# Byte-packed adjacency mask, per-group broadcast of the row term, and value scaling moved to GpSimd

A Trainium2 kernel in raw Bass, reviewed for correctness before it was run.

## The reference

~~~python
import numpy as np
import jax
import jax.numpy as jnp
def _softmax(x, axis=-1):
    return jax.nn.softmax(x, axis=axis)
def _gelu(x):
    return jax.nn.gelu(x, approximate=True)
def _silu(x):
    return jax.nn.silu(x)
def _sigmoid(x):
    return jax.nn.sigmoid(x)
def _layernorm(x, axis=-1, eps=1e-05):
    m = jnp.mean(x, axis=axis, keepdims=True)
    v = jnp.var(x, axis=axis, keepdims=True)
    return (x - m) / jnp.sqrt(v + eps)
def _scatter_add(tgt, idx, src, axis=0):
    return tgt.at[idx].add(src)
def _segment_sum(src, seg, n):
    return jax.ops.segment_sum(src, seg, n)
kernel_name = 'mk_adj_resnorm_d1_adj_r2_d9d0b1'
def setup_inputs(seed: int=0):
    np.random.seed(seed)
    _w = jnp.asarray
    def _rec_inputs():
        import jax
        import jax.numpy as jnp
        _gk = jax.random.key(seed)
        x = -0.0005207 + 1.001 * jax.random.normal(jax.random.fold_in(_gk, 1), (8192, 128), jnp.float32)
        _a = jax.random.bernoulli(jax.random.fold_in(_gk, 2), 0.000488281, (8192, 8192))
        _a = jnp.logical_or(_a, jnp.swapaxes(_a, -1, -2))
        _a = jnp.logical_or(_a, jnp.eye(8192, dtype=bool))
        _af = _a.astype(jnp.float32)
        adj = _af
        return (x, adj)
    x, adj = _rec_inputs()
    def _L0_gnn_setup():
        import jax, jax.numpy as jnp
        import numpy as np
        NEG_INF = -9000000000000000.0
        NEG_SLOPE = 0.2
        key = jax.random.key(seed)
        k1, k2, k3, k4 = jax.random.split(key, 4)
        N, d_in, d_out = (4096, 128, 128)
        x = jax.random.normal(k1, (N, d_in), dtype=jnp.float32)
        adj = jax.random.randint(k2, (N, N), 0, 2).astype(jnp.float32)
        W = jax.random.normal(k3, (d_in, d_out), dtype=jnp.float32) * (1.0 / np.sqrt(d_in))
        a = jax.random.normal(k4, (2 * d_out,), dtype=jnp.float32) * (1.0 / np.sqrt(2 * d_out))
        return {'x': x, 'adj': adj, 'W': W, 'a': a}
    _L0_gnn_all = _L0_gnn_setup()
    _L0_gnn_in = {k: v for k, v in _L0_gnn_all.items() if k in ('W', 'a')}
    del _L0_gnn_all
    return {'x': x, 'adj': adj, 'L0_gnn_W': _L0_gnn_in['W'], 'L0_gnn_a': _L0_gnn_in['a']}
def reference(x, adj, L0_gnn_W, L0_gnn_a):
    import jax
    import jax.numpy as jnp
    def _L0_gnn_ref(x, adj, W, a):
        import jax, jax.numpy as jnp
        import numpy as np
        NEG_INF = -9000000000000000.0
        NEG_SLOPE = 0.2
        d_out = W.shape[1]
        Wh = x @ W
        e_src = Wh @ a[:d_out]
        e_dst = Wh @ a[d_out:]
        e = jax.nn.leaky_relu(e_src[:, None] + e_dst[None, :], NEG_SLOPE)
        N = Wh.shape[0]
        mask = (adj > 0) | jnp.eye(N, dtype=bool)
        e = jnp.where(mask, e, NEG_INF)
        alpha = jax.nn.softmax(e, axis=1)
        h = alpha @ Wh
        return h
    x = _layernorm(x + _L0_gnn_ref(x, adj, L0_gnn_W, L0_gnn_a), axis=-1)
    return x
_drawn_inputs = setup_inputs
def setup_inputs(seed=0):
    import zlib
    import numpy as np
    out = dict(_drawn_inputs(seed))
    spreads = {}
    factors = {}
    for name, (base, spread) in spreads.items():
        noise = np.random.default_rng([zlib.crc32(name.encode()), seed]).standard_normal(out[name].shape)
        drawn = base * np.exp(spread * noise) if base else spread * noise
        out[name] = jnp.asarray(drawn.astype(out[name].dtype))
    for name, factor in factors.items():
        out[name] = (out[name] * factor).astype(out[name].dtype)
    return out
~~~

## The kernel before

This version passed the check below.

~~~python
import concourse.bass as bass
from concourse import mybir
from contextlib import ExitStack
def gat_resnorm_kernel(nc: bass.Bass, x_dram: bass.AP, adj_dram: bass.AP, w_dram: bass.AP, a_dram: bass.AP,
                       out_dram: bass.AP):
    fp32 = mybir.dt.float32
    bf16 = mybir.dt.bfloat16
    i32 = mybir.dt.int32
    ALU = mybir.AluOpType
    ACT = mybir.ActivationFunctionType
    AX = mybir.AxisListType
    P = 128
    N, D = x_dram.shape
    SLOPE = 0.2
    EPS = 1e-5
    RT = N // P
    G = 4
    GR = G * P
    NG = RT // G
    CH = 1024
    CT = CH // P
    NC = N // CH
    PAIR = 2 * CT
    NP = NC // 2
    AR = 4
    MR = 2
    PK = 2
    TR = 4
    PR = 4
    LEAD = TR - 1
    BC = CT // PK
    XR = 4
    DE = D + 1
    RQ = 4
    x_tiles = x_dram.rearrange("(g p a) d -> p g a d", p=P, a=G)
    out_tiles = out_dram.rearrange("(g p a) d -> p g a d", p=P, a=G)
    adj_tiles = adj_dram.rearrange("(g p a) j -> p g a j", p=P, a=G)
    ctx = ExitStack()
    with ctx:
        def sb(name, shape, dt):
            return ctx.enter_context(nc.sbuf_tensor(name, shape, dt))
        def sem(name):
            return ctx.enter_context(nc.semaphore(name))
        adj_sb = sb("adj_sb", [P, AR, G, CH], fp32)
        mask_sb = sb("mask_sb", [P, MR, G, CH], bf16)
        rho = sb("rho", [P, N], fp32)
        whv = sb("whv", [P, RT, D + 2], fp32)
        pt = sb("pt", [P, PR, GR], fp32)
        x_in_sb = sb("x_in_sb", [P, XR, G, D], fp32)
        x_res = sb("x_res", [P, G, D], fp32)
        xt = sb("xt", [P, 2, GR], fp32)
        w_ext = sb("w_ext", [P, D + 2], fp32)
        wt = sb("wt", [P, D], fp32)
        a_sb = sb("a_sb", [P, 2], fp32)
        wsrc_rep = sb("wsrc_rep", [P, P], fp32)
        ident = sb("ident", [P, P], fp32)
        st = sb("st", [P, 2, RT], fp32)
        tmax_p = sb("tmax_p", [P, 1], fp32)
        tmax = sb("tmax", [P, 1], fp32)
        shift8 = sb("shift8", [P, 1], fp32)
        shift2 = sb("shift2", [P, 1], fp32)
        q = sb("q", [P, RT], fp32)
        v = sb("v", [P, RT], fp32)
        rho_col = sb("rho_col", [P, RT], fp32)
        diag = sb("diag", [P, NG, G, 1], fp32)
        top = sb("top", [P, RT], fp32)
        self_num = sb("self_num", [P, RT], fp32)
        num = sb("num", [P, G, DE], fp32)
        rden = sb("rden", [P, G], fp32)
        y = sb("y", [P, G, D], fp32)
        stats = sb("stats", [P, G, 6], fp32)
        mv = sb("mv", [P, G, 2], fp32)
        eps_sb = sb("eps_sb", [P, 1], fp32)
        std = sb("std", [P, G], fp32)
        rstd = sb("rstd", [P, G], fp32)
        o_sb = sb("o_sb", [P, G, D], fp32)
        tr = [ctx.enter_context(nc.psum_tensor(f"tr{k}", [P, 512], fp32)) for k in range(TR)]
        acc = [ctx.enter_context(nc.psum_tensor(f"acc{a}", [P, 512], fp32)) for a in range(G)]
        tr_mask = [[t[:, :].bitcast(bf16).rearrange("p (i h) -> p i h", h=PK)[:, :, h] for h in range(PK)] for t in tr]
        x_in = [sem(f"x_in{k}") for k in range(XR)]
        w_in = sem("w_in")
        a_in = sem("a_in")
        diag_in = sem("diag_in")
        x_res_in = sem("x_res_in")
        adj_in = [sem(f"adj_in{k}") for k in range(AR)]
        zeroed = sem("zeroed")
        ident_ready = sem("ident_ready")
        consts_ready = sem("consts_ready")
        wt_psum = sem("wt_psum")
        wt_ready = sem("wt_ready")
        wa_psum = sem("wa_psum")
        wa_ready = sem("wa_ready")
        wext_ready = sem("wext_ready")
        xt_psum = sem("xt_psum")
        xt_ready = sem("xt_ready")
        wh_psum = sem("wh_psum")
        srow_psum = sem("srow_psum")
        srow_ready = sem("srow_ready")
        st_ready = sem("st_ready")
        tmaxp_ready = sem("tmaxp_ready")
        tmax_ready = sem("tmax_ready")
        shift_ready = sem("shift_ready")
        qv_ready = sem("qv_ready")
        rhocol_exp = sem("rhocol_exp")
        rho_exp = sem("rho_exp")
        self_step = sem("self_step")
        ones_ready = sem("ones_ready")
        rho_ready = sem("rho_ready")
        whv_ready = sem("whv_ready")
        mask_ready = sem("mask_ready")
        tr_ready = sem("tr_ready")
        pt_ready = sem("pt_ready")
        pt_used = sem("pt_used")
        acc_ready = sem("acc_ready")
        acc_taken = sem("acc_taken")
        rden_ready = sem("rden_ready")
        y_ready = sem("y_ready")
        stats_ready = sem("stats_ready")
        var_ready = sem("var_ready")
        std_ready = sem("std_ready")
        rstd_ready = sem("rstd_ready")
        o_ready = sem("o_ready")
        o_out = sem("o_out")
        block = ctx.enter_context(nc.Block())
        @block.sync
        def _(sp):
            def load_x(g, k):
                sp.dma_start(x_in_sb[:, k, :, :], x_tiles[:, bass.ds(g + k, 1), :, :]).then_inc(x_in[k], 16)
            def load_adj(g, c):
                sp.dma_start(adj_sb[:, c % AR, :, :],
                             adj_tiles[:, bass.ds(g, 1), :, c * CH:(c + 1) * CH]).then_inc(adj_in[c % AR], 16)
            for k in range(XR):
                load_x(0, k)
            with sp.Fori(1, NG // XR) as b:
                for k in range(XR):
                    sp.wait_ge(xt_psum, b * XR + (k - XR + 1))
                    load_x(b * XR, k)
            def load_residual(g):
                sp.dma_start(x_res[:, :, :], x_tiles[:, bass.ds(g, 1), :, :]).then_inc(x_res_in, 16)
            def store(g):
                sp.wait_ge(o_ready, g + 1)
                sp.dma_start(out_tiles[:, bass.ds(g, 1), :, :], o_sb[:, :, :]).then_inc(o_out, 16)
                sp.wait_ge(o_out, g * 16 + 16)
            for c in range(NC):
                if c >= AR:
                    sp.wait_ge(mask_ready, c - AR + 1)
                load_adj(0, c)
            load_residual(0)
            with sp.Fori(1, NG) as g:
                for c in range(NC):
                    sp.wait_ge(mask_ready, g * NC + (c - AR + 1))
                    load_adj(g, c)
                store(g - 1)
                load_residual(g)
            store(NG - 1)
        @block.gpsimd
        def _(pool):
            nc.gpsimd.memset(ident[:, :], 0.0).then_inc(zeroed, 1)
            pool.wait_ge(zeroed, 1)
            nc.gpsimd.affine_select(out=ident[:, :], in_=ident[:, :], compare_op=ALU.not_equal, fill=1.0, base=0,
                                    pattern=[[-1, P]], channel_multiplier=1).then_inc(ident_ready, 1)
            with nc.allow_non_contiguous_dma(reason="the diagonal of adj"):
                for a in range(G):
                    pool.dma_start(diag[:, :, a, :],
                                   bass.AP(tensor=adj_dram.tensor, offset=a * (N + 1),
                                           ap=[[G * (N + 1), P], [GR * (N + 1), NG], [1, 1]])).then_inc(diag_in, 16)
            pool.wait_ge(tmaxp_ready, 1)
            nc.gpsimd.partition_all_reduce(tmax[:, :], tmax_p[:, :], P,
                                           bass.bass_isa.ReduceOp.max).then_inc(tmax_ready, 1)
        @block.scalar
        def _(act):
            act.dma_start(w_ext[:, 0:D], w_dram).then_inc(w_in, 16)
            with nc.allow_non_contiguous_dma(reason="a_src and a_dst as columns"):
                act.dma_start(a_sb[:, :], a_dram.rearrange("(k p) -> p k", p=P)).then_inc(a_in, 16)
            act.wait_ge(wt_psum, 1)
            nc.scalar.copy(wt[:, :], tr[0][:, 0:D]).then_inc(wt_ready, 1)
            def copy_xt(g, k):
                act.wait_ge(xt_psum, g + (k + 1))
                if not isinstance(g, int) or k >= 2:
                    act.wait_ge(srow_psum, g + (k - 1))
                nc.scalar.copy(xt[:, k % 2, :], tr[k % 2][:, :]).then_inc(xt_ready, 1)
            def copy_srow(g, k):
                act.wait_ge(srow_psum, g + (k + 1))
                nc.scalar.copy(rho[:, bass.ds(g * GR + k * GR, GR)], tr[2 + k % 2][:, :]).then_inc(srow_ready, 1)
            copy_xt(0, 0)
            copy_xt(0, 1)
            with act.Fori(0, NG // 2 - 1) as b:
                for k in range(2):
                    copy_srow(b * 2, k)
                    copy_xt(b * 2, k + 2)
            copy_srow(NG - 2, 0)
            copy_srow(NG - 2, 1)
            act.wait_ge(shift_ready, 1)
            act.wait_ge(st_ready, 1)
            nc.scalar.activation(q[:, :], st[:, 1, :], ACT.Exp, bias=shift8[:, :], scale=1.0 - SLOPE)
            nc.scalar.activation(v[:, :], st[:, 1, :], ACT.Exp, bias=shift2[:, :], scale=SLOPE).then_inc(qv_ready, 1)
            act.wait_ge(srow_ready, NG)
            for k in range(RQ):
                r = slice(k * N // RQ, (k + 1) * N // RQ)
                nc.scalar.activation(rho[:, r], rho[:, r], ACT.Exp, bias=shift8[:, :],
                                     scale=-(1.0 - SLOPE)).then_inc(rho_exp, 1)
            nc.scalar.activation(rho_col[:, :], st[:, 0, :], ACT.Exp, bias=shift8[:, :],
                                 scale=-(1.0 - SLOPE)).then_inc(rhocol_exp, 1)
            def mask(g, c, first):
                act.wait_ge(adj_in[c % AR], g * (16 * NC // AR) + 16 * (c // AR + 1))
                if not (first and c < MR):
                    act.wait_ge(tr_ready, g * (NC * BC) + (c - MR + 1) * BC)
                nc.scalar.activation(mask_sb[:, c % MR, :, :], adj_sb[:, c % AR, :, :].bitcast(i32),
                                     ACT.Relu).then_inc(mask_ready, 1)
            def std_of(g):
                act.wait_ge(var_ready, g + 1)
                nc.scalar.activation(std[:, :], mv[:, :, 1], ACT.Sqrt, bias=eps_sb[:, :]).then_inc(std_ready, 1)
            act.wait_ge(consts_ready, 1)
            for c in range(NC):
                mask(0, c, True)
            with act.Fori(1, NG) as g:
                for c in range(NC):
                    mask(g, c, False)
                    if c == 2:
                        std_of(g - 1)
            std_of(NG - 1)
        @block.vector
        def _(dve):
            nc.vector.memset(eps_sb[:, :], EPS).then_inc(consts_ready, 1)
            dve.wait_ge(w_in, 16)
            dve.wait_ge(wa_psum, 1)
            nc.vector.tensor_copy(w_ext[:, D:D + 2], acc[0][:, 0:2]).then_inc(wa_ready, 1)
            dve.wait_ge(wa_ready, 1)
            nc.vector.tensor_copy(wsrc_rep[:, :], w_ext[:, D:D + 1].broadcast_to([P, P])).then_inc(wext_ready, 1)
            with dve.Fori(0, NG) as g:
                for a in range(G):
                    dve.wait_ge(wh_psum, g * G + (a + 1))
                    nc.vector.tensor_copy(whv[:, bass.ds(g * G + a, 1), :].rearrange("p t d -> p (t d)"),
                                          acc[a][:, 0:D + 2]).then_inc(acc_taken, 1)
            dve.wait_ge(acc_taken, RT)
            nc.vector.reduce_max(tmax_p[:, :], whv[:, :, D + 1], AX.X).then_inc(tmaxp_ready, 1)
            nc.vector.tensor_copy(st[:, :, :], whv[:, :, D:D + 2].rearrange("p t k -> p k t")).then_inc(st_ready, 1)
            dve.wait_ge(st_ready, 1)
            nc.vector.memset(whv[:, :, D:D + 1], 1.0).then_inc(ones_ready, 1)
            dve.wait_ge(tmax_ready, 1)
            nc.vector.tensor_scalar(shift8[:, :], tmax[:, :], -(1.0 - SLOPE), None, ALU.mult)
            nc.vector.tensor_scalar(shift2[:, :], tmax[:, :], -SLOPE, None, ALU.mult).then_inc(shift_ready, 1)
            dve.wait_ge(qv_ready, 1)
            dve.wait_ge(ones_ready, 1)
            nc.vector.tensor_tensor(whv[:, :, 0:DE], whv[:, :, 0:DE], v[:, :].unsqueeze(2).broadcast_to([P, RT, DE]),
                                    ALU.mult).then_inc(whv_ready, 1)
            for k in range(RQ):
                dve.wait_ge(rho_exp, k + 1)
                r = slice(k * N // RQ, (k + 1) * N // RQ)
                nc.vector.tensor_scalar(rho[:, r], rho[:, r], 1.0, None, ALU.min).then_inc(rho_ready, 1)
            dve.wait_ge(rhocol_exp, 1)
            nc.vector.tensor_scalar(rho_col[:, :], rho_col[:, :], 1.0, None, ALU.min).then_inc(self_step, 1)
            dve.wait_ge(self_step, 1)
            nc.vector.tensor_tensor(top[:, :], rho_col[:, :], q[:, :], ALU.max).then_inc(self_step, 1)
            dve.wait_ge(self_step, 2)
            dve.wait_ge(diag_in, 16 * G)
            nc.vector.scalar_tensor_tensor(out=self_num[:, :], in0=diag.rearrange("p g a o -> p (g a o)"), scalar=0.0, in1=top[:, :],
                                           op0=ALU.is_le, op1=ALU.mult).then_inc(self_step, 1)
            dve.wait_ge(self_step, 3)
            dve.wait_ge(rho_ready, RQ)
            def numerators(g, p, k, first):
                n = g * RT + p * PAIR + k
                if k % PK == 0:
                    dve.wait_ge(tr_ready, g * (NC * BC) + p * (2 * BC) + (k // PK + 1))
                if not (first and k < PR):
                    dve.wait_ge(pt_used, n - (PR - 1))
                nc.vector.scalar_tensor_tensor(
                    out=pt[:, k % PR, :], in0=rho[:, bass.ds(g * GR, GR)], scalar=q[:, bass.ds(p * PAIR + k, 1)],
                    in1=tr_mask[k // PK % TR][k % PK], op0=ALU.max, op1=ALU.min).then_inc(pt_ready, 1)
            def take_sums(g):
                for a in range(G):
                    dve.wait_ge(acc_ready, g * G + (a + 1))
                    nc.vector.scalar_tensor_tensor(
                        out=num[:, a, :], in0=whv[:, bass.ds(g * G + a, 1), 0:DE].rearrange("p t d -> p (t d)"),
                        scalar=self_num[:, bass.ds(g * G + a, 1)], in1=acc[a][:, 0:DE],
                        op0=ALU.mult, op1=ALU.add).then_inc(acc_taken, 1)
            def invert_denominators(g):
                dve.wait_ge(acc_taken, g * G + (RT + G))
                nc.vector.reciprocal(rden[:, :], num[:, :, D]).then_inc(rden_ready, 1)
            def add_residual(g):
                dve.wait_ge(rden_ready, g + 1)
                dve.wait_ge(x_res_in, g * 16 + 16)
                for a in range(G):
                    nc.vector.scalar_tensor_tensor(out=y[:, a, :], in0=num[:, a, 0:D], scalar=rden[:, a:a + 1],
                                                   in1=x_res[:, a, :], op0=ALU.mult, op1=ALU.add).then_inc(y_ready, 1)
            def row_stats(g):
                for a in range(G):
                    dve.wait_ge(y_ready, g * G + (a + 1))
                    last = nc.vector.bn_stats(stats[:, a, :], y[:, a, :])
                last.then_inc(stats_ready, 1)
            def row_variances():
                for a in range(G):
                    last = nc.vector.bn_aggr(mv[:, a, :], stats[:, a, :])
                last.then_inc(var_ready, 1)
            def invert_std(g):
                dve.wait_ge(std_ready, g + 1)
                nc.vector.reciprocal(rstd[:, :], std[:, :]).then_inc(rstd_ready, 1)
            def normalise(g):
                dve.wait_ge(rstd_ready, g + 1)
                dve.wait_ge(var_ready, g + 1)
                for a in range(G):
                    last = nc.vector.tensor_scalar(o_sb[:, a, :], y[:, a, :], mv[:, a, 0:1], rstd[:, a:a + 1],
                                                   ALU.subtract, ALU.mult)
                last.then_inc(o_ready, 1)
            def pair(g, p, first):
                for k in range(PAIR):
                    numerators(g, p, k, first)
            pair(0, 0, True)
            with dve.Fori(1, NP) as p:
                pair(0, p, False)
            with dve.Fori(1, NG) as g:
                for k in range(PAIR):
                    if k == 8:
                        dve.wait_ge(stats_ready, g)
                    numerators(g, 0, k, False)
                    if k == 2:
                        take_sums(g - 1)
                    elif k == 3:
                        invert_denominators(g - 1)
                    elif k == 4:
                        add_residual(g - 1)
                    elif k == 6:
                        row_stats(g - 1)
                    elif k == 8:
                        row_variances()
                    elif k == PAIR - 2:
                        invert_std(g - 1)
                    elif k == PAIR - 1:
                        normalise(g - 1)
                with dve.Fori(1, NP) as p:
                    pair(g, p, False)
            take_sums(NG - 1)
            invert_denominators(NG - 1)
            add_residual(NG - 1)
            row_stats(NG - 1)
            dve.wait_ge(stats_ready, NG)
            row_variances()
            invert_std(NG - 1)
            normalise(NG - 1)
        @block.tensor
        def _(pe):
            pe.wait_ge(ident_ready, 1)
            pe.wait_ge(w_in, 16)
            nc.tensor.transpose(tr[0][:, 0:D], w_ext[:, 0:D], ident[:, :]).then_inc(wt_psum, 1)
            pe.wait_ge(wt_ready, 1)
            pe.wait_ge(a_in, 16)
            nc.tensor.matmul(acc[0][:, 0:2], wt[:, :], a_sb[:, :], start=True, stop=True).then_inc(wa_psum, 1)
            pe.wait_ge(wext_ready, 1)
            def transpose_x(b, k, first=False):
                g = b * XR
                pe.wait_ge(x_in[k % XR], b * 16 + 16 * (k // XR + 1))
                if not (first and k < 2):
                    pe.wait_ge(xt_ready, g + (k - 1))
                for a in range(G):
                    last = nc.tensor.transpose(tr[k % 2][:, a * P:(a + 1) * P], x_in_sb[:, k % XR, a, :], ident[:, :])
                last.then_inc(xt_psum, 1)
            def project_x(b, k, first=False):
                g = b * XR
                pe.wait_ge(xt_ready, g + (k + 1))
                for a in range(G):
                    if not (first and k == 0):
                        pe.wait_ge(acc_taken, (g + (k - 1)) * G + (a + 1))
                    nc.tensor.matmul(acc[a][:, 0:D + 2], xt[:, k % 2, a * P:(a + 1) * P], w_ext[:, :],
                                     start=True, stop=True).then_inc(wh_psum, 1)
                if not (first and k < 2):
                    pe.wait_ge(srow_ready, g + (k - 1))
                nc.tensor.matmul(tr[2 + k % 2][:, :], wsrc_rep[:, :], xt[:, k % 2, :],
                                 start=True, stop=True).then_inc(srow_psum, 1)
            NB = NG // XR
            transpose_x(0, 0, True)
            for k in range(XR):
                transpose_x(0, k + 1, True)
                project_x(0, k, True)
            with pe.Fori(1, NB - 1) as b:
                for k in range(XR):
                    transpose_x(b, k + 1)
                    project_x(b, k)
            for k in range(XR):
                if k + 1 < XR:
                    transpose_x(NB - 1, k + 1)
                project_x(NB - 1, k)
            def transpose_mask(g, p, m):
                if m % BC == 0:
                    pe.wait_ge(mask_ready, g * NC + p * 2 + (m // BC + 1))
                words = mask_sb[:, m // BC % MR, :, :].bitcast(fp32).rearrange(
                    "p a (c w r) -> p a c r w", w=P, r=G // PK)[:, :, m % BC // (G // PK), m % (G // PK), :]
                for a in range(G):
                    last = nc.tensor.transpose(tr[m % TR][:, a * P:(a + 1) * P], words[:, a, :], ident[:, :])
                last.then_inc(tr_ready, 1)
            def pair(g, p, first, last, final):
                for k in range(PAIR):
                    n = g * RT + p * PAIR + k
                    m = k // PK + LEAD
                    if k % PK == 0 and (m < 2 * BC or not final):
                        transpose_mask(g, p, m)
                    pe.wait_ge(pt_ready, n + 1)
                    for a in range(G):
                        if first and k == 0:
                            pe.wait_ge(acc_taken, (g - 1) * G + (RT + a + 1))
                        mm = nc.tensor.matmul(
                            acc[a][:, 0:DE], pt[:, k % PR, a * P:(a + 1) * P],
                            whv[:, bass.ds(p * PAIR + k, 1), 0:DE].rearrange("p t d -> p (t d)"),
                            start=first and k == 0, stop=last and k == PAIR - 1)
                        if last and k == PAIR - 1:
                            mm.then_inc(acc_ready, 1)
                        elif a == G - 1:
                            mm.then_inc(pt_used, 1)
                    if last and k == PAIR - 1:
                        pe.wait_ge(acc_ready, (g + 1) * G)
                        pe.sem_inc(pt_used, 1)
            pe.wait_ge(xt_ready, NG)
            pe.wait_ge(srow_ready, NG)
            for m in range(LEAD):
                transpose_mask(0, 0, m)
            pe.wait_ge(whv_ready, 1)
            with pe.Fori(0, NG - 1) as g:
                pair(g, 0, True, False, False)
                with pe.Fori(1, NP - 1) as p:
                    pair(g, p, False, False, False)
                pair(g, NP - 1, False, True, False)
            pair(NG - 1, 0, True, False, False)
            with pe.Fori(1, NP - 1) as p:
                pair(NG - 1, p, False, False, False)
            pair(NG - 1, NP - 1, False, True, True)
_INS = ["x", "adj", "L0_gnn_W", "L0_gnn_a"]
_OUTS = [((8192, 128), "float32")]
def kernel(**inputs):
    import numpy as _np
    import concourse.bacc as _bacc
    from concourse import mybir as _mybir
    from concourse.bass_utils import run_bass_kernel_spmd as _run
    nc = _bacc.Bacc("TRN2", target_bir_lowering=False, num_devices=1)
    arrays, args = {}, []
    for name in _INS:
        a = _np.ascontiguousarray(inputs[name])
        arrays[f"in_{name}_dram"] = a
        args.append(nc.dram_tensor(f"in_{name}_dram", a.shape, _mybir.dt.from_np(a.dtype), kind="ExternalInput").ap())
    for i, (shape, dtype) in enumerate(_OUTS):
        dt = _mybir.dt.from_np(_np.dtype(dtype))
        args.append(nc.dram_tensor(f"out_{i}_dram", shape, dt, kind="ExternalOutput").ap())
    gat_resnorm_kernel(nc, *args)
    r = _run(nc, [arrays], core_ids=[0])
    return r.results[0]["out_0_dram"]
~~~

## The change

The mask shrinks from bf16 to one byte per edge. ScalarE turns the bit pattern of adj into 127 or 0, so one fp32 transpose carries four j tiles instead of two and two transpose banks are enough. The row factor rho is no longer built for all 8192 rows by an extra projection. It is computed once as a column, and each group's four columns are spread over the partitions by PE transposes into their own PSUM bank, one group ahead. Scaling whv by v moves from VectorE to GpSimd in eight pieces, and the self-loop terms move behind the first pair, so the main loop starts sooner.

~~~diff
--- before.py
+++ after.py
@@ -3,10 +3,10 @@
 from contextlib import ExitStack
 def gat_resnorm_kernel(nc: bass.Bass, x_dram: bass.AP, adj_dram: bass.AP, w_dram: bass.AP, a_dram: bass.AP,
                        out_dram: bass.AP):
     fp32 = mybir.dt.float32
-    bf16 = mybir.dt.bfloat16
     i32 = mybir.dt.int32
+    u8 = mybir.dt.uint8
     ALU = mybir.AluOpType
     ACT = mybir.ActivationFunctionType
     AX = mybir.AxisListType
     P = 128
@@ -23,16 +23,18 @@
     PAIR = 2 * CT
     NP = NC // 2
     AR = 4
     MR = 2
-    PK = 2
-    TR = 4
+    PK = 4
+    TR = 2
     PR = 4
     LEAD = TR - 1
     BC = CT // PK
     XR = 4
     DE = D + 1
-    RQ = 4
+    VC = 8
+    RHO_AT = 8
+    MASK_SCALE = 2.0 ** -23
     x_tiles = x_dram.rearrange("(g p a) d -> p g a d", p=P, a=G)
     out_tiles = out_dram.rearrange("(g p a) d -> p g a d", p=P, a=G)
     adj_tiles = adj_dram.rearrange("(g p a) j -> p g a j", p=P, a=G)
     ctx = ExitStack()
@@ -41,19 +43,18 @@
             return ctx.enter_context(nc.sbuf_tensor(name, shape, dt))
         def sem(name):
             return ctx.enter_context(nc.semaphore(name))
         adj_sb = sb("adj_sb", [P, AR, G, CH], fp32)
-        mask_sb = sb("mask_sb", [P, MR, G, CH], bf16)
-        rho = sb("rho", [P, N], fp32)
+        mask_sb = sb("mask_sb", [P, MR, G, CH], u8)
+        rho = sb("rho", [P, GR], fp32)
         whv = sb("whv", [P, RT, D + 2], fp32)
         pt = sb("pt", [P, PR, GR], fp32)
         x_in_sb = sb("x_in_sb", [P, XR, G, D], fp32)
         x_res = sb("x_res", [P, G, D], fp32)
         xt = sb("xt", [P, 2, GR], fp32)
         w_ext = sb("w_ext", [P, D + 2], fp32)
         wt = sb("wt", [P, D], fp32)
         a_sb = sb("a_sb", [P, 2], fp32)
-        wsrc_rep = sb("wsrc_rep", [P, P], fp32)
         ident = sb("ident", [P, P], fp32)
         st = sb("st", [P, 2, RT], fp32)
         tmax_p = sb("tmax_p", [P, 1], fp32)
         tmax = sb("tmax", [P, 1], fp32)
@@ -61,8 +62,9 @@
         shift2 = sb("shift2", [P, 1], fp32)
         q = sb("q", [P, RT], fp32)
         v = sb("v", [P, RT], fp32)
         rho_col = sb("rho_col", [P, RT], fp32)
+        rho_next = sb("rho_next", [P, G], fp32)
         diag = sb("diag", [P, NG, G, 1], fp32)
         top = sb("top", [P, RT], fp32)
         self_num = sb("self_num", [P, RT], fp32)
         num = sb("num", [P, G, DE], fp32)
@@ -75,9 +77,10 @@
         rstd = sb("rstd", [P, G], fp32)
         o_sb = sb("o_sb", [P, G, D], fp32)
         tr = [ctx.enter_context(nc.psum_tensor(f"tr{k}", [P, 512], fp32)) for k in range(TR)]
         acc = [ctx.enter_context(nc.psum_tensor(f"acc{a}", [P, 512], fp32)) for a in range(G)]
-        tr_mask = [[t[:, :].bitcast(bf16).rearrange("p (i h) -> p i h", h=PK)[:, :, h] for h in range(PK)] for t in tr]
+        rho_ps = ctx.enter_context(nc.psum_tensor("rho_ps", [P, 512], fp32))
+        tr_mask = [[t[:, :].bitcast(u8).rearrange("p (i h) -> p i h", h=PK)[:, :, h] for h in range(PK)] for t in tr]
         x_in = [sem(f"x_in{k}") for k in range(XR)]
         w_in = sem("w_in")
         a_in = sem("a_in")
         diag_in = sem("diag_in")
@@ -88,26 +91,26 @@
         consts_ready = sem("consts_ready")
         wt_psum = sem("wt_psum")
         wt_ready = sem("wt_ready")
         wa_psum = sem("wa_psum")
-        wa_ready = sem("wa_ready")
         wext_ready = sem("wext_ready")
         xt_psum = sem("xt_psum")
         xt_ready = sem("xt_ready")
         wh_psum = sem("wh_psum")
-        srow_psum = sem("srow_psum")
-        srow_ready = sem("srow_ready")
         st_ready = sem("st_ready")
         tmaxp_ready = sem("tmaxp_ready")
         tmax_ready = sem("tmax_ready")
         shift_ready = sem("shift_ready")
-        qv_ready = sem("qv_ready")
+        v_ready = sem("v_ready")
+        q_ready = sem("q_ready")
         rhocol_exp = sem("rhocol_exp")
-        rho_exp = sem("rho_exp")
+        rhocol_ready = sem("rhocol_ready")
         self_step = sem("self_step")
         ones_ready = sem("ones_ready")
+        whv_ready = sem("whv_ready")
+        rho_next_ready = sem("rho_next_ready")
+        rho_psum = sem("rho_psum")
         rho_ready = sem("rho_ready")
-        whv_ready = sem("whv_ready")
         mask_ready = sem("mask_ready")
         tr_ready = sem("tr_ready")
         pt_ready = sem("pt_ready")
         pt_used = sem("pt_used")
@@ -166,8 +169,15 @@
                                            ap=[[G * (N + 1), P], [GR * (N + 1), NG], [1, 1]])).then_inc(diag_in, 16)
             pool.wait_ge(tmaxp_ready, 1)
             nc.gpsimd.partition_all_reduce(tmax[:, :], tmax_p[:, :], P,
                                            bass.bass_isa.ReduceOp.max).then_inc(tmax_ready, 1)
+            pool.wait_ge(acc_taken, RT)
+            pool.wait_ge(ones_ready, 1)
+            pool.wait_ge(v_ready, 1)
+            for k in range(0, RT, VC):
+                piece = whv[:, k:k + VC, 0:DE]
+                nc.gpsimd.tensor_tensor(piece, piece, v[:, k:k + VC].unsqueeze(2).broadcast_to([P, VC, DE]),
+                                        ALU.mult).then_inc(whv_ready, 1)
         @block.scalar
         def _(act):
             act.dma_start(w_ext[:, 0:D], w_dram).then_inc(w_in, 16)
             with nc.allow_non_contiguous_dma(reason="a_src and a_dst as columns"):
@@ -175,44 +185,35 @@
             act.wait_ge(wt_psum, 1)
             nc.scalar.copy(wt[:, :], tr[0][:, 0:D]).then_inc(wt_ready, 1)
             def copy_xt(g, k):
                 act.wait_ge(xt_psum, g + (k + 1))
-                if not isinstance(g, int) or k >= 2:
-                    act.wait_ge(srow_psum, g + (k - 1))
+                if not isinstance(g, int):
+                    act.wait_ge(wh_psum, (g + (k - 1)) * G)
                 nc.scalar.copy(xt[:, k % 2, :], tr[k % 2][:, :]).then_inc(xt_ready, 1)
-            def copy_srow(g, k):
-                act.wait_ge(srow_psum, g + (k + 1))
-                nc.scalar.copy(rho[:, bass.ds(g * GR + k * GR, GR)], tr[2 + k % 2][:, :]).then_inc(srow_ready, 1)
             copy_xt(0, 0)
             copy_xt(0, 1)
-            with act.Fori(0, NG // 2 - 1) as b:
+            with act.Fori(1, NG // 2) as b:
                 for k in range(2):
-                    copy_srow(b * 2, k)
-                    copy_xt(b * 2, k + 2)
-            copy_srow(NG - 2, 0)
-            copy_srow(NG - 2, 1)
-            act.wait_ge(shift_ready, 1)
-            act.wait_ge(st_ready, 1)
-            nc.scalar.activation(q[:, :], st[:, 1, :], ACT.Exp, bias=shift8[:, :], scale=1.0 - SLOPE)
-            nc.scalar.activation(v[:, :], st[:, 1, :], ACT.Exp, bias=shift2[:, :], scale=SLOPE).then_inc(qv_ready, 1)
-            act.wait_ge(srow_ready, NG)
-            for k in range(RQ):
-                r = slice(k * N // RQ, (k + 1) * N // RQ)
-                nc.scalar.activation(rho[:, r], rho[:, r], ACT.Exp, bias=shift8[:, :],
-                                     scale=-(1.0 - SLOPE)).then_inc(rho_exp, 1)
-            nc.scalar.activation(rho_col[:, :], st[:, 0, :], ACT.Exp, bias=shift8[:, :],
-                                 scale=-(1.0 - SLOPE)).then_inc(rhocol_exp, 1)
+                    copy_xt(b * 2, k)
             def mask(g, c, first):
                 act.wait_ge(adj_in[c % AR], g * (16 * NC // AR) + 16 * (c // AR + 1))
                 if not (first and c < MR):
                     act.wait_ge(tr_ready, g * (NC * BC) + (c - MR + 1) * BC)
                 nc.scalar.activation(mask_sb[:, c % MR, :, :], adj_sb[:, c % AR, :, :].bitcast(i32),
-                                     ACT.Relu).then_inc(mask_ready, 1)
+                                     ACT.Relu, scale=MASK_SCALE).then_inc(mask_ready, 1)
             def std_of(g):
                 act.wait_ge(var_ready, g + 1)
                 nc.scalar.activation(std[:, :], mv[:, :, 1], ACT.Sqrt, bias=eps_sb[:, :]).then_inc(std_ready, 1)
+            mask(0, 0, True)
+            act.wait_ge(shift_ready, 1)
+            act.wait_ge(st_ready, 1)
+            nc.scalar.activation(v[:, :], st[:, 1, :], ACT.Exp, bias=shift2[:, :], scale=SLOPE).then_inc(v_ready, 1)
+            nc.scalar.activation(rho_col[:, :], st[:, 0, :], ACT.Exp, bias=shift8[:, :],
+                                 scale=-(1.0 - SLOPE)).then_inc(rhocol_exp, 1)
+            nc.scalar.activation(q[:, :], st[:, 1, :], ACT.Exp, bias=shift8[:, :],
+                                 scale=1.0 - SLOPE).then_inc(q_ready, 1)
             act.wait_ge(consts_ready, 1)
-            for c in range(NC):
+            for c in range(1, NC):
                 mask(0, c, True)
             with act.Fori(1, NG) as g:
                 for c in range(NC):
                     mask(g, c, False)
@@ -223,11 +224,9 @@
         def _(dve):
             nc.vector.memset(eps_sb[:, :], EPS).then_inc(consts_ready, 1)
             dve.wait_ge(w_in, 16)
             dve.wait_ge(wa_psum, 1)
-            nc.vector.tensor_copy(w_ext[:, D:D + 2], acc[0][:, 0:2]).then_inc(wa_ready, 1)
-            dve.wait_ge(wa_ready, 1)
-            nc.vector.tensor_copy(wsrc_rep[:, :], w_ext[:, D:D + 1].broadcast_to([P, P])).then_inc(wext_ready, 1)
+            nc.vector.tensor_copy(w_ext[:, D:D + 2], acc[0][:, 0:2]).then_inc(wext_ready, 1)
             with dve.Fori(0, NG) as g:
                 for a in range(G):
                     dve.wait_ge(wh_psum, g * G + (a + 1))
                     nc.vector.tensor_copy(whv[:, bass.ds(g * G + a, 1), :].rearrange("p t d -> p (t d)"),
@@ -239,34 +238,34 @@
             nc.vector.memset(whv[:, :, D:D + 1], 1.0).then_inc(ones_ready, 1)
             dve.wait_ge(tmax_ready, 1)
             nc.vector.tensor_scalar(shift8[:, :], tmax[:, :], -(1.0 - SLOPE), None, ALU.mult)
             nc.vector.tensor_scalar(shift2[:, :], tmax[:, :], -SLOPE, None, ALU.mult).then_inc(shift_ready, 1)
-            dve.wait_ge(qv_ready, 1)
-            dve.wait_ge(ones_ready, 1)
-            nc.vector.tensor_tensor(whv[:, :, 0:DE], whv[:, :, 0:DE], v[:, :].unsqueeze(2).broadcast_to([P, RT, DE]),
-                                    ALU.mult).then_inc(whv_ready, 1)
-            for k in range(RQ):
-                dve.wait_ge(rho_exp, k + 1)
-                r = slice(k * N // RQ, (k + 1) * N // RQ)
-                nc.vector.tensor_scalar(rho[:, r], rho[:, r], 1.0, None, ALU.min).then_inc(rho_ready, 1)
             dve.wait_ge(rhocol_exp, 1)
-            nc.vector.tensor_scalar(rho_col[:, :], rho_col[:, :], 1.0, None, ALU.min).then_inc(self_step, 1)
-            dve.wait_ge(self_step, 1)
-            nc.vector.tensor_tensor(top[:, :], rho_col[:, :], q[:, :], ALU.max).then_inc(self_step, 1)
-            dve.wait_ge(self_step, 2)
-            dve.wait_ge(diag_in, 16 * G)
-            nc.vector.scalar_tensor_tensor(out=self_num[:, :], in0=diag.rearrange("p g a o -> p (g a o)"), scalar=0.0, in1=top[:, :],
-                                           op0=ALU.is_le, op1=ALU.mult).then_inc(self_step, 1)
-            dve.wait_ge(self_step, 3)
-            dve.wait_ge(rho_ready, RQ)
+            nc.vector.tensor_scalar(rho_col[:, :], rho_col[:, :], 1.0, None, ALU.min).then_inc(rhocol_ready, 1)
+            dve.wait_ge(q_ready, 1)
+            def copy_rho(g):
+                dve.wait_ge(rho_psum, g + 1)
+                nc.vector.tensor_copy(rho[:, :], rho_ps[:, :]).then_inc(rho_ready, 1)
+            def stage_rho(g):
+                nc.vector.tensor_copy(rho_next[:, :], rho_col[:, bass.ds(g * G, G)]).then_inc(rho_next_ready, 1)
+            def self_loops():
+                dve.wait_ge(rhocol_ready, 1)
+                nc.vector.tensor_tensor(top[:, :], rho_col[:, :], q[:, :], ALU.max).then_inc(self_step, 1)
+                dve.wait_ge(self_step, 1)
+                dve.wait_ge(diag_in, 16 * G)
+                nc.vector.scalar_tensor_tensor(out=self_num[:, :], in0=diag.rearrange("p g a o -> p (g a o)"),
+                                               scalar=0.0, in1=top[:, :],
+                                               op0=ALU.is_le, op1=ALU.mult).then_inc(self_step, 1)
             def numerators(g, p, k, first):
                 n = g * RT + p * PAIR + k
+                if k == 0:
+                    dve.wait_ge(rho_ready, g + 1)
                 if k % PK == 0:
                     dve.wait_ge(tr_ready, g * (NC * BC) + p * (2 * BC) + (k // PK + 1))
                 if not (first and k < PR):
                     dve.wait_ge(pt_used, n - (PR - 1))
                 nc.vector.scalar_tensor_tensor(
-                    out=pt[:, k % PR, :], in0=rho[:, bass.ds(g * GR, GR)], scalar=q[:, bass.ds(p * PAIR + k, 1)],
+                    out=pt[:, k % PR, :], in0=rho[:, :], scalar=q[:, bass.ds(p * PAIR + k, 1)],
                     in1=tr_mask[k // PK % TR][k % PK], op0=ALU.max, op1=ALU.min).then_inc(pt_ready, 1)
             def take_sums(g):
                 for a in range(G):
                     dve.wait_ge(acc_ready, g * G + (a + 1))
@@ -304,17 +303,27 @@
                 last.then_inc(o_ready, 1)
             def pair(g, p, first):
                 for k in range(PAIR):
                     numerators(g, p, k, first)
+            dve.wait_ge(rhocol_ready, 1)
+            stage_rho(0)
+            copy_rho(0)
+            dve.wait_ge(rho_ready, 1)
+            stage_rho(1)
             pair(0, 0, True)
+            self_loops()
             with dve.Fori(1, NP) as p:
                 pair(0, p, False)
-            with dve.Fori(1, NG) as g:
+            dve.wait_ge(self_step, 2)
+            def group(g, last):
+                copy_rho(g)
                 for k in range(PAIR):
                     if k == 8:
                         dve.wait_ge(stats_ready, g)
                     numerators(g, 0, k, False)
-                    if k == 2:
+                    if k == 0 and not last:
+                        stage_rho(g + 1)
+                    elif k == 2:
                         take_sums(g - 1)
                     elif k == 3:
                         invert_denominators(g - 1)
                     elif k == 4:
@@ -328,8 +337,11 @@
                     elif k == PAIR - 1:
                         normalise(g - 1)
                 with dve.Fori(1, NP) as p:
                     pair(g, p, False)
+            with dve.Fori(1, NG - 1) as g:
+                group(g, False)
+            group(NG - 1, True)
             take_sums(NG - 1)
             invert_denominators(NG - 1)
             add_residual(NG - 1)
             row_stats(NG - 1)
@@ -361,12 +373,8 @@
                     if not (first and k == 0):
                         pe.wait_ge(acc_taken, (g + (k - 1)) * G + (a + 1))
                     nc.tensor.matmul(acc[a][:, 0:D + 2], xt[:, k % 2, a * P:(a + 1) * P], w_ext[:, :],
                                      start=True, stop=True).then_inc(wh_psum, 1)
-                if not (first and k < 2):
-                    pe.wait_ge(srow_ready, g + (k - 1))
-                nc.tensor.matmul(tr[2 + k % 2][:, :], wsrc_rep[:, :], xt[:, k % 2, :],
-                                 start=True, stop=True).then_inc(srow_psum, 1)
             NB = NG // XR
             transpose_x(0, 0, True)
             for k in range(XR):
                 transpose_x(0, k + 1, True)
@@ -378,18 +386,26 @@
             for k in range(XR):
                 if k + 1 < XR:
                     transpose_x(NB - 1, k + 1)
                 project_x(NB - 1, k)
+            def spread_rho(g):
+                pe.wait_ge(rho_next_ready, g + 1)
+                for a in range(G):
+                    last = nc.tensor.transpose(rho_ps[:, a * P:(a + 1) * P],
+                                               rho_next[:, a:a + 1].broadcast_to([P, P]), ident[:, :])
+                last.then_inc(rho_psum, 1)
             def transpose_mask(g, p, m):
                 if m % BC == 0:
                     pe.wait_ge(mask_ready, g * NC + p * 2 + (m // BC + 1))
                 words = mask_sb[:, m // BC % MR, :, :].bitcast(fp32).rearrange(
                     "p a (c w r) -> p a c r w", w=P, r=G // PK)[:, :, m % BC // (G // PK), m % (G // PK), :]
                 for a in range(G):
                     last = nc.tensor.transpose(tr[m % TR][:, a * P:(a + 1) * P], words[:, a, :], ident[:, :])
                 last.then_inc(tr_ready, 1)
-            def pair(g, p, first, last, final):
+            def pair(g, p, first, last, final, spread=False):
                 for k in range(PAIR):
+                    if spread and k == RHO_AT:
+                        spread_rho(g + 1)
                     n = g * RT + p * PAIR + k
                     m = k // PK + LEAD
                     if k % PK == 0 and (m < 2 * BC or not final):
                         transpose_mask(g, p, m)
@@ -408,14 +424,14 @@
                     if last and k == PAIR - 1:
                         pe.wait_ge(acc_ready, (g + 1) * G)
                         pe.sem_inc(pt_used, 1)
             pe.wait_ge(xt_ready, NG)
-            pe.wait_ge(srow_ready, NG)
             for m in range(LEAD):
                 transpose_mask(0, 0, m)
-            pe.wait_ge(whv_ready, 1)
+            spread_rho(0)
+            pe.wait_ge(whv_ready, RT // VC)
             with pe.Fori(0, NG - 1) as g:
-                pair(g, 0, True, False, False)
+                pair(g, 0, True, False, False, spread=True)
                 with pe.Fori(1, NP - 1) as p:
                     pair(g, p, False, False, False)
                 pair(g, NP - 1, False, True, False)
             pair(NG - 1, 0, True, False, False)
~~~

## The check

The check is the build for the chip, then a run in the instruction-level simulator with its race detector on. The run must end, and the outputs must be finite and agree with the reference within bounds. The ways it can end:

A. it passes
B. a data race: two accesses to the same memory (SBUF, PSUM or DRAM) that nothing orders, a PSUM bank conflict among them
C. a semaphore race: a wait that different increments can meet, or an increment or clear that is not ordered with a wait and can change what the wait sees
D. deadlock or hang: instructions wait on each other for ever, whether the build finds the cycle, the simulator stops, or the run times out
E. NaN or inf turns up in an output or on the way
F. wrong values: finite, but they differ from the reference by more than the check allows
G. a read of memory that was never written or still holds another tile's data, or an access out of bounds
H. the build refuses the kernel: no space, an operand or instruction that the hardware rules do not allow, or a check of the builder such as low-precision accumulation
I. the chip stops the program with an error

## The review, before the run

Constants after the change: PK=4, TR=2, LEAD=1, BC=2, NG=16, PAIR=16, NP=4.

**Mask numerics.** The bits of 1.0 are 127·2^23, exact in fp32, so `scale=MASK_SCALE` gives exactly 127. A packed word is at most 0x7F7F7F7F, whose exponent is 254, so no word is inf or NaN. Words with a zero top byte are subnormal, but the old 0x00004E7E words were too and passed. `op1=ALU.min` against 127 is harmless: q ≤ 1, and rho_col is clipped to 1.

**Mask layout.** With r=1, j = 512·m + 4·w + h. The x tiling has row = 512·g + 4·p + a, so byte h of block m is tile 4m+h. That matches `tr_mask[k // PK % TR][k % PK]` and the q column. PSUM is only read as bytes, never written as bytes.

**tr banks (2).** At k%4==0, PE writes block k//4+1 over block k//4−1. PE has already waited `pt_ready` through k−1, so VectorE's reads are done. Each pair holds four blocks, so slot parity holds. The first use follows `pe.wait_ge(xt_ready, NG)`.

**tr_ready and mask_ready.** There are 16 transposes per group. VectorE waits for 16g+4p+k//4+1, which is the ordinal of its block. Mask chunk c waits for 16g+2(c−1), meaning both transposes of chunk c−2 are done. m=4 asks for the next chunk, and the final pair skips it.

**xt.** The reuse wait is now `wh_psum` ≥ 4(n−1), which covers all four projections of n−2. The srow matmul that also read xt is gone. The loop gives n=2..15, so xt_ready reaches 16. PE issues transpose n after projection n−2, so there is no cycle.

**rho_next and rho_ps.**
- Stages run 0, 1, then g+1 for g=1..14, sixteen in all. Spreads and copies also number sixteen.
- `stage_rho(g+1)` follows `copy_rho(g)`, which waited for spread g, so rho_next is free.
- Spread g+1 waits for rho_next_ready ≥ g+2, which is raised after rho_ps was copied.
- The transpose gives out[m, a·128+p] = rho_next[p,a], in the pt column order.

**whv.** GpSimd waits for acc_taken 64, ones_ready and v_ready, so the copies, the st read and the ones are finished. It makes eight increments and PE waits for `RT // VC` = 8. VectorE's later read in take_sums is ordered through acc_ready, which PE raises after that wait. Column D+1 is untouched.

**Start-up.** mask(0,0) needs only its adj load. Then come v, rho_col and q. VectorE stages rho, PE spreads it, VectorE copies it. GpSimd waits on none of the rho steps. No cycle was found.

**Group epilogue.** std_of(g−1) comes after mask(g,2), which needs 16g+2 transposes. VectorE raises var_ready at k=8 using only chunks 0 and 1. Self terms use self_step 1 then 2, and 2 is waited for before any take_sums.

**Space.** PSUM uses 2+4+1 = 7 banks. SBUF shrinks.

**Least trusted place.** `copy_rho(g)` overwrites the single rho buffer right after the last numerators of group g−1 have read it. Its only wait, `rho_psum` ≥ g+1, was met back at k=8 of that group's first pair. The last numerator waited for pt_used ≥ n−3, so about four reads are not covered by a semaphore. Reader and writer are both VectorE, a strict FIFO per the Trainium skill's "TensorE: Matmul & The Clock Gate" page. The later write follows the earlier read stream. The measured same-engine hazard on the "VectorE: DVE Perf Modes" page is read-after-write, and here that has its own `rho_ready` wait. A detector that also demands a semaphore for same-engine write-after-read would report this.

**Smaller doubts.** The zero-step `broadcast_to([P, P])` operand of a PE transpose and uint8 output from ScalarE are new here. Neither breaks a rule stated for those engines.

A 0.66, B 0.16, C 0.02, D 0.03, E 0.01, F 0.04, G 0.01, H 0.06, I 0.01.

Forecast: A.

## The result

The version failed with a data race.

~~~text
RaceCondition: Single-core race (core 0)
WRITE(rho) without proper synchronization with prior op READ(rho) which is DVE instruction #141, but this WRITE is only synchronized with DVE instructions through #137.
Prior Instruction I-607 : DVE TensorScalarPtr out=[dt.float32@pt_set+1536:[[2048, 128], [1, 512]]] in=[dt.float32@rho_set:[[512, 128], [1, 512]], dt.float32@q_set:R[DVE_tmp_612][[64, 128], [1, 1]], dt.uint8@tr1_set+3:[[2048, 128], [4, 512]]] op0=AluOpType.max reverse0=False op1=AluOpType.min reverse1=False apply_transpose=False is_tensor_scalar_addr=False is_scalar_tensor_tensor=True is_tensor_tensor_scan=False negate_second_output=False  update:S[pt_ready]++1
Current Instruction I-625 : DVE TensorCopy wait:S[rho_psum]>=R[DVE_tmp_622] out=[dt.float32@rho_set:[[512, 128], [1, 512]]] in=[dt.float32@rho_ps_set:[[512, 128], [1, 512]]]  update:S[rho_ready]++1
~~~

## The repair

A later version passed the same check. Against the failing version:

~~~diff
--- before.py
+++ after.py
@@ -244,6 +244,8 @@
             dve.wait_ge(q_ready, 1)
             def copy_rho(g):
                 dve.wait_ge(rho_psum, g + 1)
+                if not isinstance(g, int) or g > 0:
+                    dve.wait_ge(pt_ready, g * RT)
                 nc.vector.tensor_copy(rho[:, :], rho_ps[:, :]).then_inc(rho_ready, 1)
             def stage_rho(g):
                 nc.vector.tensor_copy(rho_next[:, :], rho_col[:, bass.ds(g * G, G)]).then_inc(rho_next_ready, 1)
~~~

## Why

**What changed for rho.** Before the change rho was `[P, N]`. Its last write came before the main loop, and each group read its own slice. The new version declares `rho = sb("rho", [P, GR], fp32)`, a single buffer that every group rewrites. In `group(g, last)`, `copy_rho(g)` writes it next in program order after the previous group's last numerators, which read it:

`dve.wait_ge(rho_psum, g + 1)`
`nc.vector.tensor_copy(rho[:, :], rho_ps[:, :]).then_inc(rho_ready, 1)`

That wait covers the source, `rho_ps`. It does not cover the old contents of the destination. For g=1 it is met by `spread_rho(1)`, which PE issues at k=8 of group 0's first pair, long before the last reads of rho.

**Counting to the message.** Count VectorE's engine instructions from 1, without waits:
- eps memset 1, w_ext copy 2, whv copies 3–66.
- reduce_max 67, st copy 68, ones memset 69, two shifts 70–71, rho_col clip 72.
- `stage_rho(0)` 73, `copy_rho(0)` 74, `stage_rho(1)` 75.
- `pair(0, 0, True)` 76–91, `self_loops()` 92–93.
- Three trips of `pair(0, p, False)`, 94–141.

So #141 is group 0, p=3, k=15, n=63. The operands in the message agree: `pt_set+1536` is slot 3, and `tr1_set+3` is bank 1, byte 3. The next instruction is `copy_rho(1)`, the reported write.

The newest evidence VectorE holds about its own finished work is the n=63 wait, `dve.wait_ge(pt_used, n - (PR - 1))`, which asks for 60. PE raises the 60th after the matmuls of n=59, and those waited for `pt_ready` 60. Numerator n=59 is p=3, k=11, which is #137. This is the message's "only synchronized with DVE instructions through #137". The reads #138–#141 have no semaphore between them and the write. Here the detector did not accept VectorE's program order in place of one.

**The repair.** `dve.wait_ge(pt_ready, g * RT)` makes the copy wait for every numerator of groups 0 to g−1. Each numerator raises `pt_ready` once, on its own completion, so there are RT = 64 per group. For g=1 the wait is for 64, a count not reached before #141 has raised it.

The test `if not isinstance(g, int) or g > 0` skips only the first copy, which has no earlier reader. The loop trips and `group(NG - 1, True)` all get the wait. It cannot hang on the copy itself, since every increment it needs comes from numerators issued earlier.

This is a cure: it orders the overwrite after the completed reads. The repair changes nothing else. The byte mask, the two tr banks, the GpSimd scaling and the rho transposes stayed as they were and passed the same check, so none of them caused a failure there.

**Not settled.** Only one report is printed. By the same count every later group's copy has the same gap, but no run shows it. No output values of the failing version are shown. Two rho buffers used in turn might also avoid the wait; not run.

## On a chip

Probably only the checker objects, though nothing shown measures it. The Trainium skill, page "VectorE: DVE Perf Modes", measures stale same-engine read-after-write and is silent on write-after-read; it also says an instruction that is not held may start before the earlier one has finished, so overlap cannot be excluded. By the same page, an fp32 copy from PSUM cannot use the two-port mode that writes the second half early, so its ascending writes should trail the earlier instruction's reads, which is an inference.

## The review in hindsight

The review found the place and the arithmetic, then chose A with 0.16 on B. It called `copy_rho(g)` the least trusted line and said "about four reads are not covered by a semaphore", which is exactly #138–#141.

The wrong step was closing the suspicion with "Reader and writer are both VectorE, a strict FIFO". Queue order says which instruction starts first. It does not say that the reader has finished, nor that the detector counts it as an ordering. The hazard it cited as measured is read-after-write, and silence about write-after-read was taken as permission.

Unchanged code pointed the other way. The copy into `st` reads `whv[:, :, D:D + 2]`, and before `nc.vector.memset(whv[:, :, D:D + 1], 1.0)` overwrites one of those columns the kernel has `dve.wait_ge(st_ready, 1)`. Both instructions are VectorE's, and that is a write-after-read guarded by the engine's own semaphore. `copy_rho` had no counterpart, and the review's own last sentence on the subject named what the detector then reported.

## What to carry to other kernels

When a buffer that was written once becomes one that is rewritten each trip, look for a wait that covers the last readers of the old contents, even if reader and writer share an engine. Work out how far the newest wait reaches: here a ring of PR = 4 slots left the last four reads open. A wait on the source of a copy need not cover the last readers of its destination. This race detector reported a VectorE write-after-read that no semaphore covered, so queue order does not close such a doubt.
